# A change to a kernel

A Trainium2 kernel in raw Bass. Each change is traced through the code before it is run; then its result is given, and at the end why.

## The inputs

From the reference program:

~~~python
kernel_name = 'mk_xattn_seq_d1_seqx_r4_e59146'
_drawn_inputs = setup_inputs
def setup_inputs(seed: int=0):
    np.random.seed(seed)
    _w = jnp.asarray
    def _rec_inputs():
        import jax
        import jax.numpy as jnp
        _rk = jax.random.key(seed)
        x = -0.0002928 + 1 * jax.random.normal(jax.random.fold_in(_rk, 1), (8, 512, 256), jnp.float32)
        _lenS = 512 - jax.random.randint(jax.random.fold_in(_rk, 7), (8,), 0, max(1, 512 // 4) + 1, jnp.int32)
        _lenS2 = 1601 - jax.random.randint(jax.random.fold_in(_rk, 8), (8,), 0, max(1, 1601 // 4) + 1, jnp.int32)
        _ctx_1024P = jax.random.normal(jax.random.fold_in(_rk, 11), (8, 16, 256), jnp.float32)
        _ctx_1024c = jax.random.dirichlet(jax.random.fold_in(_rk, 511), 0.3 * jnp.ones((16,), jnp.float32), (8, 1601))
        _ctx_1024t = jnp.einsum('bsk,bkd->bsd', _ctx_1024c, _ctx_1024P)
        _ctx_1024t = _ctx_1024t * jax.lax.rsqrt(jnp.mean(jnp.square(_ctx_1024t)) + 1e-12) * 0.953939
        ctx_1024 = 4.13588e-05 + 0.999923 * (_ctx_1024t + 0.3 * jax.random.normal(jax.random.fold_in(_rk, 611), (8, 1601, 256), jnp.float32))
        return (x, ctx_1024)
    x, ctx_1024 = _rec_inputs()
    def _L0_xattn_setup():
        import jax, jax.numpy as jnp
        import numpy as np
        N_HEAD = 16
        Q_DIM = 256
        V_DIM = 256
        LN_EPS = 1e-05
        key = jax.random.key(seed)
        ks = jax.random.split(key, 13)
        b, lq, lv = (4, 256, 512)
        s_q = 1.0 / np.sqrt(Q_DIM)
        s_v = 1.0 / np.sqrt(V_DIM)
        return {'q': jax.random.normal(ks[0], (b, lq, Q_DIM), jnp.float32), 'k': jax.random.normal(ks[1], (b, lv, Q_DIM), jnp.float32), 'v': jax.random.normal(ks[2], (b, lv, V_DIM), jnp.float32), 'Wq': jax.random.normal(ks[3], (Q_DIM, Q_DIM), jnp.float32) * s_q, 'bq': jnp.zeros((Q_DIM,), jnp.float32), 'Wk': jax.random.normal(ks[4], (Q_DIM, Q_DIM), jnp.float32) * s_q, 'bk': jnp.zeros((Q_DIM,), jnp.float32), 'Wv': jax.random.normal(ks[5], (V_DIM, V_DIM), jnp.float32) * s_v, 'bv': jnp.zeros((V_DIM,), jnp.float32), 'Wo': jax.random.normal(ks[6], (V_DIM, V_DIM), jnp.float32) * s_v, 'bo': jnp.zeros((V_DIM,), jnp.float32), 'ln_g': jnp.ones((V_DIM,), jnp.float32), 'ln_b': jnp.zeros((V_DIM,), jnp.float32)}
    _L0_xattn_all = _L0_xattn_setup()
    _L0_xattn_in = {k: v for k, v in _L0_xattn_all.items() if k in ('Wq', 'bq', 'Wk', 'bk', 'Wv', 'bv', 'Wo', 'bo', 'ln_g', 'ln_b')}
    del _L0_xattn_all
    return {'x': x, 'ctx_1024': ctx_1024, 'L0_xattn_Wq': _L0_xattn_in['Wq'], 'L0_xattn_bq': _L0_xattn_in['bq'], 'L0_xattn_Wk': _L0_xattn_in['Wk'], 'L0_xattn_bk': _L0_xattn_in['bk'], 'L0_xattn_Wv': _L0_xattn_in['Wv'], 'L0_xattn_bv': _L0_xattn_in['bv'], 'L0_xattn_Wo': _L0_xattn_in['Wo'], 'L0_xattn_bo': _L0_xattn_in['bo'], 'L0_xattn_ln_g': _L0_xattn_in['ln_g'], 'L0_xattn_ln_b': _L0_xattn_in['ln_b']}
def setup_inputs(seed=0):
    import zlib
    import numpy as np
    out = dict(_drawn_inputs(seed))
    spreads = {'L0_xattn_bq': (0.0, 0.401),
     'L0_xattn_bk': (0.0, 0.8),
     'L0_xattn_bv': (0.0, 0.1),
     'L0_xattn_bo': (0.0, 0.1),
     'L0_xattn_ln_g': (1.0, 0.2),
     'L0_xattn_ln_b': (0.0, 0.1)}
    factors = {}
    for name, (base, spread) in spreads.items():
        noise = np.random.default_rng([zlib.crc32(name.encode()), seed]).standard_normal(out[name].shape)
        drawn = base * np.exp(spread * noise) if base else spread * noise
        out[name] = jnp.asarray(drawn.astype(out[name].dtype))
    for name, factor in factors.items():
        out[name] = (out[name] * factor).astype(out[name].dtype)
    return out
~~~

## The kernel

This version passes the check below. Parts that the changes do not touch are left out, as marked.

~~~python
from contextlib import ExitStack
import concourse.bass as bass
from concourse import mybir
F32 = mybir.dt.float32
F32R = mybir.dt.float32r
BF16 = mybir.dt.bfloat16
ALU = mybir.AluOpType
ACT = mybir.ActivationFunctionType
AX = mybir.AxisListType
P = 128
BANK = 512
BATCHES, QUERIES, DIM = 8, 512, 256
KEYS = 1601
HEADS, HD = 16, 16
LN_EPS = 1e-5
HALVES = DIM // P
GROUP = 4
GROUPS = HEADS // GROUP
PAIRS = GROUP // 2
QTILES = QUERIES // P
FULL = KEYS // P
REST = KEYS - FULL * P
KTILES = FULL + 1
WIDE = KEYS // BANK
EVEN = REST + REST % 2
KP = 1604
VW = HD + 1
SCALE = 1.0 / HD ** 0.5
assert QUERIES == BANK and KEYS == WIDE * BANK + REST and QTILES * EVEN <= BANK
HI, LO = 0, 1
PROD = 3 * HD
ROWS = PROD + 2
TILE = 64
PRODUCTS = [(HI, HI), (LO, HI), (HI, LO)]
KWIDE = [402, 402, 400, 400]
KFIRST = [sum(KWIDE[:j]) for j in range(4)]
KPIECES = len(KWIDE)
assert sum(KWIDE) == KP
VTILES = 2
VPIECES = -(-KTILES // VTILES)
PBUFS = 2
UNITS = BATCHES * GROUPS
TILES = UNITS * KTILES
IN_BATCH = GROUPS * KTILES
LEAD = 18
# ... lines 46 to 48 left out
RING = 4
assert TILES % 2 == 0
def period(u):
    items = []
    for p in range(PAIRS):
        items += [("Y", u, p, t, c, i) for t in range(QTILES) for c in range(WIDE) for i in range(2)]
        items += [("R", u, p, 0), ("R", u, p, 1)]
    return items
# ... lines 57 to 64 stand in the diff
           + [(24 + 2 * j, ("pv", j)) for j in range(VPIECES)]
           + [(38 + 2 * j, ("pk", 1, j)) for j in range(KPIECES)])
ENDING = ([(3 + t, ("o", t)) for t in range(QTILES)] + [(8, ("n", 0)), (9, ("n", 1))]
# ... lines 68 to 70 left out
class Plan:
    def __init__(self):
        self.items = []
        maxima = []
# ... lines 75 to 91 stand in the diff
                self.gaps[s, k] = self.extras(s) if what == "extra" else self.take_maxima(what)
        self.ending = self.add([of_batch(it, BATCHES - 1) for _, it in ENDING])
        assert self.taken == len(maxima) and not self.owed
        self.at = {it: n for n, it in enumerate(self.items)}
        self.dve_items = [n for n, it in enumerate(self.items) if it[0] not in BY_ACT]
        order = list(self.dve_items)
# ... lines 98 to 106 left out
        for n, it in enumerate(self.items):
            bank = min(range(RING), key=lambda i: -1 if last[i] is None else last[i])
# ... lines 109 to 112 left out
    def add(self, items):
        n = len(self.items)
        self.items += items
        return range(n, n + len(items))
    def take_maxima(self, count):
        items = []
        for it in self.maxima[self.taken:self.taken + count]:
            items.append(it)
            self.taken += 1
            for u in [u for u in self.owed if self.taken == self.owed[u]]:
                items.append(("m", u))
                del self.owed[u]
            if is_last_maxima(it):
                self.owed[it[1]] = min(self.taken + TURN_AT, len(self.maxima))
                if self.owed[it[1]] == self.taken:
                    items.append(("m", it[1]))
                    del self.owed[it[1]]
        return self.add(items)
    def extras(self, s):
        b, at = divmod(s, IN_BATCH)
        items = []
        if b:
            items += [of_batch(it, b - 1) for tile, it in ENDING if tile in (at, at + 1)]
# ... lines 136 to 142 stand in the diff
    vunits = nc.dram_tensor("vunits", [BATCHES, GROUPS, P, KTILES * GROUP * VW], F32, kind="Internal").ap()
    with ExitStack() as stack:
        def sb(name, shape, dt):
            return stack.enter_context(nc.sbuf_tensor(name, shape, dt))
        def sem(name):
            return stack.enter_context(nc.semaphore(name))
        ident = sb("ident", [P, P], F32)
        zero = sb("zero", [P, 1], F32)
# ... lines 151 to 156 stand in the diff
        x_in = sb("x_in", [P, HALVES, QUERIES], F32)
        ctx_in = sb("ctx_in", [P, HALVES, KP], F32)
        ctxT = [sb(f"ctxT{n}", [P, HALVES, KP], F32R) for n in (HI, LO)]
        xT = [sb(f"xT{n}", [P, HALVES, QUERIES], F32R) for n in (HI, LO)]
        whole = sb("whole", [P, KP], F32)
        high = sb("high", [P, KP], F32R)
        v_stage = sb("v_stage", [P, GROUPS, KTILES, GROUP, VW], F32)
        keys = [sb(f"keys{g}", [P, PAIRS, KP], F32R) for g in range(GROUPS)]
# ... lines 165 to 168 left out
        SHIFTS = 2 * PAIRS * QTILES
        neg = [sb(f"neg{n}", [P, SHIFTS], F32) for n in range(2)]
        negT = [[sb(f"negT{n}{part}", [SHIFTS, P], F32R) for part in (HI, LO)] for n in range(2)]
        def over(tensor, start, *dims):
            n = 1
            for d in dims:
                n *= d
            names = "abc"[:len(dims)]
            return tensor[:, start:start + n].rearrange(
                f"p ({' '.join(names)}) -> p {' '.join(names)}", **dict(zip(names, dims)))
        flat = probs[:, :, :].rearrange("p a b -> p (a b)")
        w_in = over(flat, 0, 3, HALVES, DIM)
        o_out = sb("o_out", [P, GROUPS, QUERIES], F32)
# ... lines 182 to 187 stand in the diff
        ctx_flat = ctx_in[:, :, :].rearrange("p h k -> p (h k)")
        o_norm = over(ctx_flat, 0, QTILES, HEADS, HD)
        o_normT = over(ctx_flat, QTILES * DIM, QTILES, HALVES, P)
        y = sb("y", [P, QTILES, DIM], F32)
        stats = sb("stats", [P, QTILES, 6], F32)
# ... lines 193 to 199 left out
        wv_loaded = sem("wv_loaded")
# ... lines 201 to 207 left out
        bv_spread = sem("bv_spread")
        bv_timed = sem("bv_timed")
        bias_made = sem("bias_made")
        keys_ones = [sem(f"keys_ones{g}") for g in range(GROUPS)]
        weights_hi = sem("weights_hi")
# ... lines 213 to 218 stand in the diff
        ctx_split = sem("ctx_split")
        q_high = sem("q_high")
        q_split = sem("q_split")
        k_high = [sem(f"k_high{m}") for m in range(HALVES)]
        k_split = [sem(f"k_split{m}") for m in range(HALVES)]
        first_q_written = [sem(f"first_q_written{m}") for m in range(HALVES)]
# ... lines 225 to 234 stand in the diff
        kq_loaded = [sem(f"kq_loaded{g}") for g in range(GROUPS)]
        v_loaded = [sem(f"v_loaded{g}") for g in range(GROUPS)]
        item_made = sem("item_made")
        dve_took = sem("dve_took")
        act_took = sem("act_took")
# ... lines 240 to 254 left out
        out_written = sem("out_written")
        last_scaled = sem("last_scaled")
# ... lines 257 to 264 stand in the diff
        def bank_of(n):
            return ring[plan.banks[n]]
        def took(n):
            return (plan.act_number if plan.items[n][0] in BY_ACT else plan.dve_number)[n] + 1
        block = stack.enter_context(nc.Block())
        @block.sync
        def _(sp):
            def load_x(b):
                sp.dma_start(x_in[:, :, :], xT_in[b].rearrange("(h p) q -> p h q", p=P)).then_inc(x_loaded, 16)
            def load_ctx(b):
                sp.dma_start(ctx_in[:, :, :], ctxT_in[b].rearrange("(h p) k -> p h k", p=P)).then_inc(ctx_loaded, 16)
            def store_first_q():
                for m in range(HALVES):
                    cols = slice(m * QUERIES, (m + 1) * QUERIES)
                    for part, src in ((HI, q_high0), (LO, q_whole0)):
                        sp.dma_start(qparts[0, 2 * m:2 * m + 2, :, :, part * HD:(part + 1) * HD, :].rearrange(
                            "g p i r q -> (g p i) r q"), src[:, cols]).then_inc(first_q_written[m], 16)
            def store_first_k():
                for part, src in ((HI, high_f32), (LO, whole[:, :])):
                    sp.dma_start(kparts[0, 0:2, :, :, part * HD:(part + 1) * HD, :].rearrange(
                        "g p i r k -> (g p i) r k"), src).then_inc(first_k_written, 16)
# ... lines 286 to 303 left out
            def place_shift(u):
                b, g = divmod(u, GROUPS)
                sp.wait_ge(dve_took, took(plan.at["m", u]))
                n = PAIRS * QTILES
                for i in range(2):
                    for half in (HI, LO):
                        row = TILE * i + PROD + half
                        sp.dma_start(qrys[g][row:row + 1, :, :].bitcast(F32).rearrange("o p (t j) -> o (p t) j", j=P),
                                     negT[u % 2][half][i * n:(i + 1) * n, :].bitcast(F32)
                                     ).then_inc(shift_placed[g], 16)
# ... lines 314 to 350 stand in the diff
            sp.wait_ge(v_written, 16)
            load_v(0, 0)
            place_shift(0)
            load_v(0, 1)
            sp.wait_ge(first_lo, 3)
            load_ctx(1)
            sp.wait_ge(k_written[1], 16 * KQ_STORES)
            sp.wait_ge(keys_ones[2], 1)
# ... lines 359 to 361 left out
            sp.wait_ge(keys_ones[3], 1)
# ... lines 363 to 365 left out
            for b in range(BATCHES - 1):
# ... lines 367 to 388 left out
                sp.wait_ge(act_took, took(plan.at["pv", n, VPIECES - 1]))
# ... lines 390 to 408 left out
        def _(pool):
# ... lines 410 to 413 left out
            pool.wait_ge(consts_cleared, 4)
            pool.affine_select(out=ident[:, :], in_=ident[:, :], compare_op=ALU.not_equal, fill=1.0, base=0,
# ... lines 416 to 422 stand in the diff
                pool.tensor_tensor(xT[HI][:, :, :], x_in[:, :, :], zero[:, 0:1].unsqueeze(2).to_broadcast([P, HALVES, QUERIES]),
                                   ALU.add).then_inc(x_split, 1)
                pool.wait_ge(x_split, CTX_STEPS * (n - 1) + 1)
# ... lines 426 to 432 stand in the diff
                pool.wait_ge(ctx_split, CTX_STEPS * (n - 1) + 1)
                pool.tensor_tensor(ctxT[LO][:, :, :], ctx_in[:, :, :], ctxT[HI][:, :, :].bitcast(F32), ALU.subtract
                                   ).then_inc(ctx_split, 1)
            def split_projection(before, width, made_high, made):
                pool.tensor_tensor(high[:, 0:width], whole[:, 0:width], zero[:, 0:1].to_broadcast([P, width]), ALU.add
                                   ).then_inc(made_high, 1)
                pool.wait_ge(made_high, before + 1)
                pool.tensor_tensor(whole[:, 0:width].bitcast(F32R), whole[:, 0:width], high_f32[:, 0:width],
                                   ALU.subtract).then_inc(made, 1)
                pool.wait_ge(made, before + 1)
            def store_q(b):
                for m in range(HALVES):
                    cols = slice(m * QUERIES, (m + 1) * QUERIES)
                    for part, src in ((HI, high_f32), (LO, whole)):
                        pool.dma_start(qparts[b, 2 * m:2 * m + 2, :, :, part * HD:(part + 1) * HD, :].rearrange(
                            "g p i r q -> (g p i) r q"), src[:, cols]).then_inc(q_written[m], 16)
            def store_k(b, m):
                place = (k_high0, k_whole0) if b == 0 else (high_f32, whole[:, :])
                for part, src in zip((HI, LO), place):
                    pool.dma_start(kparts[b, 2 * m:2 * m + 2, :, :, part * HD:(part + 1) * HD, :].rearrange(
                        "g p i r k -> (g p i) r k"), src).then_inc(k_written[m], 16)
            def residual(b):
                pool.dma_start(y[:, :, :], x[b].rearrange("(t p) d -> p t d", p=P)).then_inc(resid_loaded, 16)
                pool.wait_ge(resid_loaded, 16 * (b + 1))
                for t in range(QTILES):
                    pool.tensor_tensor(y[:, t, :], y[:, t, :], bo_row[:, :], ALU.add).then_inc(resid_ready, 1)
            def root(b):
                for t in range(QTILES):
                    base = NORM_STEPS * QTILES * b + 2 * t
                    pool.wait_ge(mv_ready, QTILES * b + t + 1)
                    pool.tensor_tensor(rstd[:, t, 0:1], mv[:, t, 1:2], eps[:, :], ALU.add).then_inc(norm_step, 1)
# ... lines 464 to 466 left out
            def scale_and_store(b):
                for t in range(QTILES):
                    base = NORM_STEPS * QTILES * b + 2 * QTILES + 2 * t
                    pool.wait_ge(z_ready, QTILES * b + t + 1)
                    pool.tensor_tensor(y[:, t, :], y[:, t, :], g_row[:, :], ALU.mult).then_inc(norm_step, 1)
                    pool.wait_ge(norm_step, base + 1)
# ... lines 473 to 482 stand in the diff
            pool.wait_ge(k_high[1], 1)
# ... lines 484 to 489 stand in the diff
                pool.wait_ge(act_took, took(plan.at["pq", n, HALVES - 1]))
                split_projection(b, HALVES * QUERIES, q_high, q_split)
# ... lines 492 to 497 left out
                for m in range(HALVES):
                    pool.wait_ge(act_took, took(plan.at["pk", n, m, KPIECES - 1]))
# ... lines 500 to 508 left out
            residual(b + 1)
            root(BATCHES - 1)
# ... lines 511 to 545 stand in the diff
                b = it[1]
                bank = bank_of(n)
                act.wait_ge(item_made, n + 1)
                if it[0] == "pq":
# ... lines 550 to 554 left out
                    act.activation(whole[:, m * QUERIES:(m + 1) * QUERIES], bank, ACT.Identity,
                                   bias=bq_col[:, m:m + 1]).then_inc(act_took, 1)
                elif it[0] == "pk":
# ... lines 558 to 564 left out
                    elif j == 0:
                        act.wait_ge(weights_lo, 2)
                    act.activation(dst[:, KFIRST[j]:KFIRST[j] + KWIDE[j]], bank[:, 0:KWIDE[j]], ACT.Identity,
                                   bias=bk_col[:, m:m + 1]).then_inc(act_took, 1)
                elif it[0] == "pv":
# ... lines 570 to 575 left out
                    for kt in range(VTILES * j, min(VTILES * (j + 1), KTILES)):
                        rows = P if kt < FULL else REST
                        i = kt - VTILES * j
                        last = act.activation(
                            v_stage[0:rows, :, kt, :, 0:HD],
                            bank[0:rows, i * DIM:(i + 1) * DIM].rearrange(
                                "p (g h d) -> p g h d", g=GROUPS, h=GROUP), ACT.Copy)
                    last.then_inc(act_took, 1)
                else:
                    i = it[2]
                    act.activation(o_normT[:, 2 * i:2 * i + 2, :, :].rearrange("p t h q -> p (t h q)"),
# ... lines 587 to 602 stand in the diff
                rows = P if s % KTILES < FULL else REST
                n = GROUP * s + h
                act.wait_ge(scores_ready, n + 1)
# ... lines 606 to 613 left out
            def copy_out(s):
# ... lines 615 to 618 left out
                if g == 0 and b:
                    act.wait_ge(item_made, plan.at["o", b - 1, QTILES - 1] + 1)
                act.activation(o_out[:, g, :], o_bank, ACT.Copy).then_inc(o_copied, 1)
# ... lines 622 to 638 left out
        def _(dve):
            dve.memset(o_bank, 0.0).then_inc(bank_cleared, 1)
            dve.memset(v_stage[:, :, :, :, :], 1.0).then_inc(v_ones, 1)
            dve.wait_ge(first_hi, 1)
            dve.tensor_tensor(xT[LO][:, :, :], x_in[:, :, :], xT[HI][:, :, :].bitcast(F32), ALU.subtract).then_inc(first_lo, 1)
# ... lines 644 to 669 stand in the diff
            dve.wait_ge(bias_made, 1)
            dve.memset(o_bank, 0.0).then_inc(bank_cleared, 1)
            def take(n):
                it = plan.items[n]
                bank = bank_of(n)
                dve.wait_ge(item_made, n + 1)
                if it[0] == "Y":
                    _, u, p, t, c, i = it
                    dve.tensor_reduce(mx[u % 2][:, i, p, t, c:c + 1], bank, AX.X, ALU.max).then_inc(dve_took, 1)
                elif it[0] == "R":
                    _, u, p, i = it
                    dve.tensor_reduce(mx[u % 2][:, i, p, :, WIDE],
                                      bank[:, 0:QTILES * EVEN].rearrange("p (t k) -> p t k", t=QTILES)[:, :, 0:REST],
                                      AX.X, ALU.max).then_inc(dve_took, 1)
                elif it[0] == "m":
# ... lines 685 to 688 left out
                    dve.tensor_copy(negT[u % 2][HI][:, :], bank[0:SHIFTS, 0:P]).then_inc(neg_high, 1)
                elif it[0] == "o":
# ... lines 691 to 694 left out
                    dve.reciprocal(rden[:, t, :], o[:, :, HD]).then_inc(rden_ready, 1)
                    dve.wait_ge(rden_ready, QTILES * b + t + 1)
                    dve.tensor_tensor(o_norm[:, t, :, :], o[:, :, 0:HD],
                                      rden[:, t, :].unsqueeze(2).to_broadcast([P, HEADS, HD]), ALU.mult
                                      ).then_inc(dve_took, 1)
                else:
                    _, b, t = it
                    dve.wait_ge(resid_ready, QTILES * b + t + 1)
                    dve.tensor_tensor(y[:, t, :], bank[:, 0:DIM], y[:, t, :], ALU.add).then_inc(dve_took, 1)
            def finish_turn(n):
                u = plan.items[n][1]
                dve.wait_ge(neg_high, u + 1)
                dve.tensor_tensor(negT[u % 2][LO][:, :], bank_of(n)[0:SHIFTS, 0:P],
                                  negT[u % 2][HI][:, :].bitcast(F32), ALU.subtract).then_inc(dve_took, 1)
            def negate(n):
                u = plan.items[n][1]
                dve.wait_ge(dve_took, took(n))
                dve.tensor_reduce(neg[u % 2][:, :], mx[u % 2][:, :, :, :, :].rearrange("p i h t c -> p (i h t) c"), AX.X,
                                  ALU.max, negate=True).then_inc(neg_ready, 1)
            def statistics(n):
                t = plan.items[n][2]
                dve.wait_ge(dve_took, took(n))
                dve.bn_stats(stats[:, t, :], y[:, t, :]).then_inc(stats_ready, 1)
            def aggregate(n):
                _, b, t = plan.items[n]
                dve.wait_ge(stats_ready, QTILES * b + t + 1)
                dve.bn_aggr(mv[:, t, :], stats[:, t, :]).then_inc(mv_ready, 1)
            def normalise(n):
                _, b, t = plan.items[n]
# ... lines 724 to 730 stand in the diff
            for i in range(len(order) + NORM_LAG):
                at_once = kind_at(i)[0] == "m"
                if is_last_maxima(kind_at(i - 1)) and at_once:
                    negate(order[i - 1])
                if i < len(order):
# ... lines 736 to 751 left out
            for t in range(QTILES):
                dve.wait_ge(last_scaled, t + 1)
                dve.tensor_tensor(y[:, t, :], y[:, t, :], b_row[:, :], ALU.add).then_inc(last_ready, 1)
        @block.tensor
        def _(pe):
            terms = [(k, pair) for k in range(HALVES) for pair in PRODUCTS]
            def item(n):
                it = plan.items[n]
                bank = bank_of(n)
                before = plan.waits[n]
                if before is not None:
                    pe.wait_ge(act_took if plan.items[before][0] in BY_ACT else dve_took, took(before))
# ... lines 764 to 772 stand in the diff
                    mm = pe.matmul(bank, qrys[g][rows, p, t * P:(t + 1) * P],
                                   keys[g][rows, p, c * BANK:(c + 1) * BANK], start=True, stop=True)
                elif it[0] == "R":
                    _, u, p, i = it
                    g = u % GROUPS
                    rows = slice(TILE * i, TILE * i + PROD)
                    for t in range(QTILES):
                        mm = pe.matmul(bank[:, t * EVEN:(t + 1) * EVEN], qrys[g][rows, p, t * P:(t + 1) * P],
                                       keys[g][rows, p, WIDE * BANK:WIDE * BANK + EVEN], start=True, stop=True)
                elif it[0] == "m":
                    u = it[1]
                    pe.wait_ge(neg_ready, u + 1)
                    mm = pe.transpose(bank[0:SHIFTS, 0:P], neg[u % 2][:, :], ident[:, :])
                elif it[0] == "pq":
# ... lines 787 to 789 left out
                    else:
                        pe.wait_ge(first_lo, 1)
                        pe.wait_ge(weights_lo, 1)
                    for k_mm, (k, (pw, px)) in enumerate(terms):
                        mm = pe.matmul(bank, wparts[pw][:, 0, k, m * P:(m + 1) * P], xT[px][:, k, :],
                                       start=(k_mm == 0), stop=(k_mm == len(terms) - 1))
                elif it[0] == "pk":
                    _, b, m, j = it
# ... lines 798 to 808 stand in the diff
                        pe.wait_ge(weights_lo, 2)
                    for kt in range(VTILES * j, min(VTILES * (j + 1), KTILES)):
                        w = P if kt < FULL else REST
                        i = kt - VTILES * j
                        for k_mm, (k, (pc, pw)) in enumerate(terms):
                            mm = pe.matmul(bank[0:w, i * DIM:(i + 1) * DIM],
                                           ctxT[pc][:, k, kt * P:kt * P + w], wparts[pw][:, 2, k, :],
                                           start=(k_mm == 0), stop=(k_mm == len(terms) - 1))
                elif it[0] == "o":
                    _, b, t = it
                    pe.wait_ge(o_copied, GROUPS * (b + 1))
                    for g in range(GROUPS):
                        mm = pe.transpose(bank[:, g * P:(g + 1) * P], o_out[:, g, t * P:(t + 1) * P], ident[:, :])
                elif it[0] == "n":
                    _, b, i = it
                    pe.wait_ge(dve_took, took(plan.at["o", b, 2 * i + 1]))
                    for j in range(2):
                        src = o_norm[:, 2 * i + j, :, :].rearrange("p h d -> p (h d)")
                        for h in range(HALVES):
                            mm = pe.transpose(bank[:, (j * HALVES + h) * P:(j * HALVES + h + 1) * P],
                                              src[:, h * P:(h + 1) * P], ident[:, :])
                else:
                    _, b, t = it
                    pe.wait_ge(act_took, took(plan.at["n", b, t // 2]))
                    for h in range(HALVES):
                        mm = pe.matmul(bank[:, 0:DIM], o_normT[:, t, h, :], wo[:, h, :],
# ... lines 835 to 839 left out
            def scores(s, h):
# ... lines 841 to 849 left out
                rows = slice(TILE * i, TILE * i + ROWS)
                pe.matmul(s_bank[n % SBANKS][0:w, :], keys[g][rows, p, kt * P:kt * P + w], qrys[g][rows, p, :],
                          start=True, stop=True).then_inc(scores_ready, 1)
            def times_v(s):
# ... lines 854 to 857 left out
                pe.wait_ge(probs_ready, GROUP * (s + 1))
# ... lines 859 to 863 left out
                for h in range(GROUP):
                    mm = pe.matmul(o_bank[32 * h:32 * h + VW, :], vals[g][0:w, kt, h, :],
                                   probs[0:w, s % PBUFS, h * BANK:(h + 1) * BANK],
                                   start=(kt == 0), stop=(kt == KTILES - 1))
                mm.then_inc(pv_done, 1)
            pe.wait_ge(ident_made, 1)
            for n in plan.first:
                item(n)
            pe.wait_ge(bank_cleared, 1)
            pe.wait_ge(bv_spread, 1)
            pe.wait_ge(wo_loaded, 16)
# ... lines 875 to 883 stand in the diff
                items(s, 0)
                items(s, 1)
# ... lines 886 to 904 left out
def kernel(**inputs):
# ... lines 906 to 908 left out
    nc = bacc.Bacc("TRN2", target_bir_lowering=False, num_devices=1)
    laid = {"xT": np.ascontiguousarray(np.swapaxes(inputs["x"], 1, 2))}
# ... lines 911 to 916 stand in the diff
    arrays, args = {}, []
    for name, a in laid.items():
# ... lines 919 to 924 left out
~~~

## The check

Each version is built for the chip and then run in the instruction-level simulator with its race detector on. The run must end, and the outputs must be finite and agree with the reference within bounds. A version can fail by a data race, a semaphore race, a deadlock, NaN or inf, wrong values, a read of memory that it has not written, or a refusal by the build. The simulator fills memory that was never written with NaN and refuses most reads of bytes that still belong to an earlier tile.

## Change 1, to the kernel above

~~~diff
--- before.py
+++ after.py
@@ -57,8 +57,8 @@
 def is_last_maxima(it):
     return it[0] == "R" and it[2:] == (PAIRS - 1, 1)
 LAST_TURN = ("m", UNITS - 1)
-BY_ACT = ("pq", "pk", "pv", "n")
-FIRST_VALUES, FIRST_MAXIMA = 3, 6
+BY_ACT = ("pq", "pk", "gk", "pv", "n")
+SOON, MAXIMA_SOON, MAXIMA_LATER = 2 * KPIECES, 2, 4
 GAPS = [(1, "extra", 1, 1), (1, 1, 1, 2)]
 PROJECT = ([(1 + m, ("pq", m)) for m in range(HALVES)]
            + [(16 + 2 * j, ("pk", 0, j)) for j in range(KPIECES)]
@@ -75,17 +75,15 @@
         for u in range(UNITS):
             maxima += period(u)
         self.maxima, self.taken, self.owed = maxima, 0, {}
-        self.first = self.add([("pq", 0, m) for m in range(HALVES)] + [("pk", 0, 0, j) for j in range(KPIECES)])
-        later = [("pv", 0, j) for j in range(VPIECES)] + [("pk", 0, 1, j) for j in range(KPIECES)]
-        self.second = self.add(later[:FIRST_VALUES])
-        later = later[FIRST_VALUES:]
-        self.ahead = range(len(self.items), len(self.items))
-        for n in range(0, len(period(0)) + LEAD, FIRST_MAXIMA):
-            self.take_maxima(min(FIRST_MAXIMA, len(period(0)) + LEAD - n))
-            self.add(later[:1])
-            later = later[1:]
-        assert not later
-        self.ahead = range(self.ahead.start, len(self.items))
+        self.first = self.add([("pq", 0, m) for m in range(HALVES)] + [("fk", 0, j) for j in range(KPIECES)])
+        later = ([("pk", 0, 0, j) for j in range(KPIECES)] + [("gk", 0, j) for j in range(KPIECES)]
+                 + [("pk", 0, 1, j) for j in range(KPIECES)] + [("pv", 0, j) for j in range(VPIECES)])
+        start = len(self.items)
+        for n, it in enumerate(later):
+            self.take_maxima(MAXIMA_SOON if n < SOON else MAXIMA_LATER)
+            self.add([it])
+        self.take_maxima(len(period(0)) + LEAD - self.taken)
+        self.ahead = range(start, len(self.items))
         self.gaps = {}
         for s in range(TILES):
             for k, what in enumerate(GAPS[s % 2]):
@@ -136,7 +134,7 @@
         if b < BATCHES - 1:
             items += [of_batch(it, b + 1) for tile, it in PROJECT if tile in (at, at + 1)]
         return self.add(items)
-def xattn_kernel(nc, xT_in, ctxT_in, x, Wq, bq, Wk, bk, Wv, bv, Wo, bo, ln_g, ln_b, out):
+def xattn_kernel(nc, xT_in, ctxT_in, bk_rows_in, x, Wq, bq, Wk, bk, Wv, bv, Wo, bo, ln_g, ln_b, out):
     plan = Plan()
     kparts = nc.dram_tensor("kparts", [BATCHES, GROUPS, PAIRS, 2, 2 * HD, KP], F32, kind="Internal").ap()
     qparts = nc.dram_tensor("qparts", [BATCHES, GROUPS, PAIRS, 2, 2 * HD, QUERIES], F32, kind="Internal").ap()
@@ -151,6 +149,7 @@
         wo = sb("wo", [P, HALVES, DIM], F32)
         wparts = [sb(f"wparts{n}", [P, 3, HALVES, DIM], F32R) for n in (HI, LO)]
         bq_col, bk_col, bv_col = (sb(n, [P, HALVES], F32) for n in ("bq_col", "bk_col", "bv_col"))
+        bk_rows = sb("bk_rows", [P, PAIRS], F32)
         bo_row, g_row, b_row = (sb(n, [P, DIM], F32) for n in ("bo_row", "g_row", "b_row"))
         minus_half = sb("minus_half", [P, 1], F32)
         eps = sb("eps", [P, 1], F32)
@@ -182,6 +181,9 @@
         o_flat = o_out[:, :, :].rearrange("p g q -> p (g q)")
         q_whole0, q_high0 = o_flat[:, 0:2 * QUERIES], o_flat[:, 2 * QUERIES:4 * QUERIES]
         k_whole0, k_high0 = flat[:, 0:KP], flat[:, 2048:2048 + KP]
+        pair_whole = flat[:, 2048:2048 + KP]
+        last_keys = keys[GROUPS - 1][:, :, :].rearrange("p a k -> p (a k)")
+        wk_rows = [over(last_keys, part * HALVES * PAIRS * P, HALVES, PAIRS, P) for part in (HI, LO)]
         bv_wide = over(vals[GROUPS - 1][:, :, :, :].rearrange("p t h w -> p (t h w)"), 0, HALVES, P)
         rden = sb("rden", [P, QTILES, HEADS], F32)
         high_f32 = high[:, :].bitcast(F32)
@@ -213,6 +215,14 @@
         weights_lo = sem("weights_lo")
         x_loaded = sem("x_loaded")
         ctx_loaded = sem("ctx_loaded")
+        first_ctx_loaded = [sem(f"first_ctx_loaded{n}") for n in range(2)]
+        rows_bias_loaded = sem("rows_bias_loaded")
+        rows_hi = sem("rows_hi")
+        rows_lo = sem("rows_lo")
+        pair_high = sem("pair_high")
+        pair_low = sem("pair_low")
+        first_q_placed = [sem(f"first_q_placed{p}") for p in range(PAIRS)]
+        first_ones_placed = sem("first_ones_placed")
         first_hi = sem("first_hi")
         first_lo = sem("first_lo")
         x_split = sem("x_split")
@@ -225,10 +235,9 @@
         first_k_written = sem("first_k_written")
         first_q_high = sem("first_q_high")
         first_q_low = sem("first_q_low")
+        first_k_made = sem("first_k_made")
         first_k_high = sem("first_k_high")
         first_k_low = sem("first_k_low")
-        first_high_placed = sem("first_high_placed")
-        first_low_placed = sem("first_low_placed")
         q_written = [sem(f"q_written{m}") for m in range(HALVES)]
         k_written = [sem(f"k_written{m}") for m in range(HALVES)]
         v_written = sem("v_written")
@@ -257,8 +266,8 @@
         last_ready = sem("last_ready")
         last_written = sem("last_written")
         KQ_DMAS = 8
-        FIRST_RUNS_Q = [(HI, 0), (LO, HD), (HI, 2 * HD)]
-        FIRST_DMAS_HI, FIRST_DMAS_LO = 2 * GROUP, 4 * GROUP
+        FIRST_RUNS_Q = [(HI, 0), (HI, 2 * HD), (LO, HD)]
+        FIRST_DMAS_Q = 2 * len(FIRST_RUNS_Q)
         KQ_STORES = 2
         CTX_STEPS = 2
         NORM_STEPS = 4
@@ -314,37 +323,40 @@
             load_x(0)
             for n, w in enumerate((Wq, Wk)):
                 sp.dma_start(w_in[:, n], w.rearrange("(h p) n -> p h n", p=P)).then_inc(weights_loaded, 16)
-            with nc.allow_non_contiguous_dma("three columns of biases"):
+            with nc.allow_non_contiguous_dma("columns of biases"):
                 for t, v in ((bq_col, bq), (bk_col, bk), (bv_col, bv)):
                     sp.dma_start(t[:, :], v.rearrange("(h p) -> p h", p=P)).then_inc(columns_loaded, 16)
-            load_ctx(0)
+                sp.dma_start(bk_rows[:, :], bk_rows_in).then_inc(rows_bias_loaded, 16)
             sp.dma_start(w_in[:, 2], Wv.rearrange("(h p) n -> p h n", p=P)).then_inc(wv_loaded, 16)
             sp.dma_start(wo[:, :, :], Wo.rearrange("(h p) n -> p h n", p=P)).then_inc(wo_loaded, 16)
-            sp.wait_ge(first_q_high, HALVES)
-            sp.wait_ge(first_q_low, 1)
             for p in range(PAIRS):
-                for i in range(2):
-                    src = slice((PAIRS * p + i) * HD, (PAIRS * p + i + 1) * HD)
-                    for part, to in FIRST_RUNS_Q:
+                for part, to in FIRST_RUNS_Q:
+                    if part == HI:
+                        sp.wait_ge(first_q_high, 1)
+                    else:
+                        sp.wait_ge(first_q_low, 1)
+                    for i in range(2):
+                        src = slice((PAIRS * p + i) * HD, (PAIRS * p + i + 1) * HD)
                         rows = slice(TILE * i + to, TILE * i + to + HD)
                         sp.dma_start(qrys[0][rows, p, :].bitcast(F32),
                                      (q_high0 if part == HI else q_whole0)[src, 0:QUERIES]
-                                     ).then_inc(first_low_placed, 16)
+                                     ).then_inc(first_q_placed[p], 16)
+            sp.wait_ge(first_q_high, HALVES)
+            store_first_q()
             sp.wait_ge(first_k_low, KPIECES)
-            sp.wait_ge(keys_ones[0], 1)
-            for p in range(PAIRS):
-                for i in range(2):
-                    src = slice((PAIRS * p + i) * HD, (PAIRS * p + i + 1) * HD)
-                    rows = slice(TILE * i + 2 * HD, TILE * i + 3 * HD)
-                    sp.dma_start(keys[0][rows, p, :].bitcast(F32), whole[src, :]).then_inc(first_low_placed, 16)
             store_first_k()
-            store_first_q()
             sp.wait_ge(first_lo, 1)
             load_x(1)
+            sp.wait_ge(dve_took, took(plan.at["fk", 0, KPIECES - 1]))
+            sp.wait_ge(pair_low, 2 * KPIECES)
+            sp.wait_ge(keys_ones[1], 1)
+            for i in range(2):
+                rows = slice(TILE * i + PROD, TILE * i + ROWS)
+                sp.dma_start(keys[0][rows, :, :].bitcast(F32), keys[1][rows, :, :].bitcast(F32)
+                             ).then_inc(first_ones_placed, 16)
             for m in range(HALVES):
                 sp.wait_ge(first_q_written[m], 16 * KQ_STORES)
             sp.wait_ge(first_k_written, 16 * KQ_STORES)
-            sp.wait_ge(keys_ones[1], 1)
             load_kq(0, 1)
             sp.wait_ge(act_took, took(plan.at["pv", 0, VPIECES - 1]))
             store_v(0)
@@ -416,7 +428,7 @@
                                pattern=[[-1, P]], channel_multiplier=1).then_inc(ident_made, 1)
             for t, v in ((bo_row, bo), (g_row, ln_g), (b_row, ln_b)):
                 pool.dma_start(t[:, :], v.partition_broadcast(P)).then_inc(rows_loaded, 16)
-            for g in range(GROUPS):
+            for g in range(1, GROUPS - 1):
                 pool.memset(keys[g][:, :, :].bitcast(F32), 1.0).then_inc(keys_ones[g], 1)
             def split_x(n):
                 pool.wait_ge(x_loaded, 16 * (n + 1))
@@ -426,7 +438,7 @@
                 pool.tensor_tensor(xT[LO][:, :, :], x_in[:, :, :], xT[HI][:, :, :].bitcast(F32), ALU.subtract
                                    ).then_inc(x_split, 1)
             def split_ctx(n):
-                pool.wait_ge(ctx_loaded, 16 * (n + 1))
+                pool.wait_ge(ctx_loaded, 16 * n)
                 pool.tensor_tensor(ctxT[HI][:, :, :], ctx_in[:, :, :],
                                    zero[:, 0:1].unsqueeze(2).to_broadcast([P, HALVES, KP]), ALU.add
                                    ).then_inc(ctx_split, 1)
@@ -473,10 +485,18 @@
                     pool.tensor_tensor(y[:, t, :], y[:, t, :], b_row[:, :], ALU.add).then_inc(norm_step, 1)
                     pool.wait_ge(norm_step, base + 2)
                     pool.dma_start(out[b, t * P:(t + 1) * P, :], y[:, t, :]).then_inc(out_written, 16)
-            pool.wait_ge(bias_made, 1)
-            residual(0)
-            pool.wait_ge(act_took, took(plan.at["pq", 0, HALVES - 1]))
-            split_x(1)
+            for j in range(KPIECES):
+                cols = slice(KFIRST[j], KFIRST[j] + KWIDE[j])
+                pool.wait_ge(act_took, took(plan.at["pk", 0, 0, j]))
+                pool.tensor_tensor(whole[:, cols].bitcast(F32R), whole[:, cols], high_f32[:, cols], ALU.subtract
+                                   ).then_inc(first_k_low, 1)
+            for j in range(KPIECES):
+                cols = slice(KFIRST[j], KFIRST[j] + KWIDE[j])
+                pool.wait_ge(act_took, took(plan.at["gk", 0, j]))
+                for i in range(2):
+                    rows = slice(TILE * i + 2 * HD, TILE * (i + 1))
+                    pool.tensor_tensor(keys[0][rows, 1, cols], pair_whole[rows, cols],
+                                       keys[0][rows, 1, cols].bitcast(F32), ALU.subtract).then_inc(pair_low, 1)
             pool.wait_ge(act_took, took(plan.at["pk", 0, 1, KPIECES - 1]))
             pool.tensor_tensor(k_high0.bitcast(F32R), k_whole0, zero[:, 0:1].to_broadcast([P, KP]), ALU.add
                                ).then_inc(k_high[1], 1)
@@ -484,6 +504,10 @@
             pool.tensor_tensor(k_whole0.bitcast(F32R), k_whole0, k_high0, ALU.subtract).then_inc(k_split[1], 1)
             pool.wait_ge(k_split[1], 1)
             store_k(0, 1)
+            pool.memset(keys[GROUPS - 1][:, :, :].bitcast(F32), 1.0).then_inc(keys_ones[GROUPS - 1], 1)
+            pool.wait_ge(bias_made, 1)
+            residual(0)
+            split_x(1)
             split_ctx(1)
             for b in range(BATCHES - 1):
                 n = b + 1
@@ -511,35 +535,52 @@
             pool.wait_ge(out_written, 16 * QTILES * (BATCHES - 1))
         @block.scalar
         def _(act):
+            for n in range(2):
+                cols = slice(n * KP // 2, (n + 1) * KP // 2)
+                act.dma_start(ctx_in[:, :, cols], ctxT_in[0].rearrange("(h p) k -> p h k", p=P)[:, :, cols]
+                              ).then_inc(first_ctx_loaded[n], 16)
             act.wait_ge(x_loaded, 16)
             act.activation(xT[HI][:, :, :], x_in[:, :, :], ACT.Copy).then_inc(first_hi, 1)
             act.wait_ge(weights_loaded, 16 * 2)
             act.activation(wparts[HI][:, 0:2, :, :], w_in[:, 0:2], ACT.Copy).then_inc(weights_hi, 1)
-            act.wait_ge(ctx_loaded, 16)
-            for j in range(0, KPIECES, 2):
-                cols = slice(KFIRST[j], KFIRST[j] + 2 * KWIDE[j])
+            act.wait_ge(weights_hi, 1)
+            for h in range(HALVES):
+                act.activation(wk_rows[HI][:, h, :, :].rearrange("p a (i r d) -> p (a i) r d", i=2, r=4),
+                               wparts[HI][:, 1, h, 0:GROUP * HD].bitcast(F32).rearrange("p (a d) -> p a d", d=HD)
+                               .unsqueeze(2).to_broadcast([P, GROUP, 4, HD]), ACT.Copy).then_inc(rows_hi, 1)
+            for n in range(2):
+                cols = slice(n * KP // 2, (n + 1) * KP // 2)
+                act.wait_ge(first_ctx_loaded[n], 16)
                 act.activation(ctxT[HI][:, :, cols], ctx_in[:, :, cols], ACT.Copy).then_inc(first_hi, 1)
-            act.wait_ge(wv_loaded, 16)
-            act.activation(wparts[HI][:, 2, :, :], w_in[:, 2], ACT.Copy).then_inc(weights_hi, 1)
             act.wait_ge(columns_loaded, 16 * 3)
+            act.wait_ge(rows_bias_loaded, 16)
             def take_first(n):
                 it = plan.items[n]
-                m = it[2]
+                bank = bank_of(n)
                 act.wait_ge(item_made, n + 1)
                 if it[0] == "pq":
+                    m = it[2]
                     cols = slice(m * QUERIES, (m + 1) * QUERIES)
-                    act.activation(q_high0[:, cols].bitcast(F32R), bank_of(n), ACT.Identity, bias=bq_col[:, m:m + 1]
+                    act.activation(q_high0[:, cols].bitcast(F32R), bank, ACT.Identity, bias=bq_col[:, m:m + 1]
                                    ).then_inc(first_q_high, 1)
-                    act.activation(q_whole0[:, cols], bank_of(n), ACT.Identity, bias=bq_col[:, m:m + 1]
+                    act.activation(q_whole0[:, cols], bank, ACT.Identity, bias=bq_col[:, m:m + 1]
+                                   ).then_inc(act_took, 1)
+                    return
+                j = it[-1]
+                cols = slice(KFIRST[j], KFIRST[j] + KWIDE[j])
+                if it[0] == "fk":
+                    act.activation(keys[0][:, 0, cols], bank[:, 0:KWIDE[j]], ACT.Identity, bias=bk_rows[:, 0:1]
+                                   ).then_inc(first_k_made, 1)
+                elif it[0] == "gk":
+                    act.activation(keys[0][:, 1, cols], bank[:, 0:KWIDE[j]], ACT.Identity, bias=bk_rows[:, 1:2]
+                                   ).then_inc(pair_high, 1)
+                    act.activation(pair_whole[:, cols], bank[:, 0:KWIDE[j]], ACT.Identity, bias=bk_rows[:, 1:2]
                                    ).then_inc(act_took, 1)
                 else:
-                    j = it[3]
-                    cols = slice(KFIRST[j], KFIRST[j] + KWIDE[j])
-                    if j == 0:
-                        act.wait_ge(first_lo, 3)
-                    act.activation(high[:, cols], bank_of(n)[:, 0:KWIDE[j]], ACT.Identity, bias=bk_col[:, m:m + 1]
+                    m = it[2]
+                    act.activation(high[:, cols], bank[:, 0:KWIDE[j]], ACT.Identity, bias=bk_col[:, m:m + 1]
                                    ).then_inc(first_k_high, 1)
-                    act.activation(whole[:, cols], bank_of(n)[:, 0:KWIDE[j]], ACT.Identity, bias=bk_col[:, m:m + 1]
+                    act.activation(whole[:, cols], bank[:, 0:KWIDE[j]], ACT.Identity, bias=bk_col[:, m:m + 1]
                                    ).then_inc(act_took, 1)
             def take(n):
                 it = plan.items[n]
@@ -587,16 +628,13 @@
                                    bank, ACT.Copy).then_inc(act_took, 1)
             for n in plan.first:
                 take_first(n)
-            act.wait_ge(first_k_high, KPIECES)
-            act.wait_ge(keys_ones[0], 1)
-            for p in range(PAIRS):
-                for i in range(2):
-                    src = slice((PAIRS * p + i) * HD, (PAIRS * p + i + 1) * HD)
-                    for to in (0, HD):
-                        rows = slice(TILE * i + to, TILE * i + to + HD)
-                        act.dma_start(keys[0][rows, p, :].bitcast(F32), high_f32[src, :]).then_inc(first_high_placed, 16)
-            for n in list(plan.second) + list(plan.ahead):
-                if plan.items[n][0] in BY_ACT:
+            act.wait_ge(wv_loaded, 16)
+            act.activation(wparts[HI][:, 2, :, :], w_in[:, 2], ACT.Copy).then_inc(weights_hi, 1)
+            for n in plan.ahead:
+                it = plan.items[n]
+                if it[0] == "gk" or it[:3] == ("pk", 0, 0):
+                    take_first(n)
+                elif it[0] in BY_ACT:
                     take(n)
             act.wait_ge(k_written[1], 16 * KQ_STORES)
             def exps(s, h):
@@ -644,26 +682,35 @@
             dve.wait_ge(weights_hi, 1)
             dve.tensor_tensor(wparts[LO][:, 0:2, :, :], w_in[:, 0:2], wparts[HI][:, 0:2, :, :].bitcast(F32), ALU.subtract
                               ).then_inc(weights_lo, 1)
-            for j in range(0, KPIECES, 2):
-                cols = slice(KFIRST[j], KFIRST[j] + 2 * KWIDE[j])
-                dve.wait_ge(first_hi, 2 + j // 2)
-                made = dve.tensor_tensor(ctxT[LO][:, :, cols], ctx_in[:, :, cols],
-                                         ctxT[HI][:, :, cols].bitcast(F32), ALU.subtract)
-                made.then_inc(first_lo, 1)
-            dve.wait_ge(first_lo, 3)
+            dve.wait_ge(weights_lo, 1)
+            for h in range(HALVES):
+                dve.tensor_copy(wk_rows[LO][:, h, :, :].rearrange("p a (i r d) -> p (a i) r d", i=2, r=4),
+                                wparts[LO][:, 1, h, 0:GROUP * HD].bitcast(F32).rearrange("p (a d) -> p a d", d=HD)
+                                .unsqueeze(2).to_broadcast([P, GROUP, 4, HD])).then_inc(rows_lo, 1)
             dve.wait_ge(columns_loaded, 16 * 3)
             dve.tensor_copy(bv_wide, bv_col[:, :].unsqueeze(2).to_broadcast([P, HALVES, P])).then_inc(bv_spread, 1)
-            dve.wait_ge(bv_spread, 1)
+            for n in range(2):
+                cols = slice(n * KP // 2, (n + 1) * KP // 2)
+                dve.wait_ge(first_hi, 2 + n)
+                dve.tensor_tensor(ctxT[LO][:, :, cols], ctx_in[:, :, cols], ctxT[HI][:, :, cols].bitcast(F32),
+                                  ALU.subtract).then_inc(first_lo, 1)
             dve.wait_ge(act_took, took(plan.at["pq", 0, HALVES - 1]))
             dve.tensor_tensor(q_whole0.bitcast(F32R), q_whole0, q_high0, ALU.subtract).then_inc(first_q_low, 1)
+            dve.wait_ge(rows_bias_loaded, 16)
+            for j in range(KPIECES):
+                n = plan.at["fk", 0, j]
+                cols = slice(KFIRST[j], KFIRST[j] + KWIDE[j])
+                dve.wait_ge(item_made, n + 1)
+                dve.wait_ge(first_k_made, j + 1)
+                for i in range(2):
+                    rows = slice(TILE * i + 2 * HD, TILE * (i + 1))
+                    made = dve.scalar_tensor_tensor(
+                        out=keys[0][rows, 0, cols], in0=bank_of(n)[rows, 0:KWIDE[j]], scalar=bk_rows[rows, 0:1],
+                        in1=keys[0][rows, 0, cols].bitcast(F32), op0=ALU.add, op1=ALU.subtract)
+                made.then_inc(dve_took, 1)
             dve.wait_ge(weights_hi, 2)
             dve.tensor_tensor(wparts[LO][:, 2, :, :], w_in[:, 2], wparts[HI][:, 2, :, :].bitcast(F32), ALU.subtract
                               ).then_inc(weights_lo, 1)
-            for j in range(KPIECES):
-                cols = slice(KFIRST[j], KFIRST[j] + KWIDE[j])
-                dve.wait_ge(act_took, took(plan.at["pk", 0, 0, j]))
-                dve.tensor_tensor(whole[:, cols].bitcast(F32R), whole[:, cols], high_f32[:, cols], ALU.subtract
-                                  ).then_inc(first_k_low, 1)
             dve.wait_ge(rows_loaded, 16 * 3)
             dve.wait_ge(bv_timed, 1)
             dve.tensor_tensor(bo_row[:, :], o_bank[:, 0:DIM], bo_row[:, :], ALU.add).then_inc(bias_made, 1)
@@ -724,7 +771,7 @@
                 dve.wait_ge(norm_step, NORM_STEPS * QTILES * b + 2 * t + 2)
                 dve.tensor_scalar(y[:, t, :], y[:, t, :], mv[:, t, 0:1], rstd[:, t, 1:2],
                                   ALU.subtract, ALU.mult).then_inc(z_ready, 1)
-            order = plan.dve_items
+            order = [n for n in plan.dve_items if plan.items[n][0] != "fk"]
             kinds = [plan.items[n] for n in order]
             def kind_at(i):
                 return kinds[i] if 0 <= i < len(kinds) else ("none",)
@@ -764,9 +811,13 @@
                 if it[0] == "Y":
                     _, u, p, t, c, i = it
                     b, g = divmod(u, GROUPS)
-                    if it[1:] == (0, 0, 0, 0, 0):
-                        pe.wait_ge(first_high_placed, 16 * FIRST_DMAS_HI)
-                        pe.wait_ge(first_low_placed, 16 * FIRST_DMAS_LO)
+                    if u == 0:
+                        if (t, c, i) == (0, 0, 0):
+                            pe.wait_ge(first_q_placed[p], 16 * FIRST_DMAS_Q)
+                        if p == 0 and t == 0 and i == 0:
+                            pe.wait_ge(dve_took, took(plan.at["fk", 0, min(c + 1, KPIECES - 1)]))
+                        elif (t, c, i) == (0, 0, 0):
+                            pe.wait_ge(pair_low, 2 * KPIECES)
                     elif it[2:] == (0, 0, 0, 0):
                         pe.wait_ge(kq_loaded[g], 16 * KQ_DMAS * (b + (g > 0)))
                     rows = slice(TILE * i, TILE * i + PROD)
@@ -798,11 +849,21 @@
                     if b:
                         pe.wait_ge(ctx_split, CTX_STEPS * b)
                     else:
-                        pe.wait_ge(first_lo, 2 + j // 2)
+                        pe.wait_ge(first_lo, 3)
                     cols = slice(KFIRST[j], KFIRST[j] + KWIDE[j])
                     for k_mm, (k, (pw, px)) in enumerate(terms):
                         mm = pe.matmul(bank[:, 0:KWIDE[j]], wparts[pw][:, 1, k, m * P:(m + 1) * P],
                                        ctxT[px][:, k, cols], start=(k_mm == 0), stop=(k_mm == len(terms) - 1))
+                elif it[0] in ("fk", "gk"):
+                    j = it[2]
+                    p = 0 if it[0] == "fk" else 1
+                    pe.wait_ge(rows_hi, HALVES)
+                    pe.wait_ge(rows_lo, HALVES)
+                    pe.wait_ge(first_lo, 2 + j // 2)
+                    cols = slice(KFIRST[j], KFIRST[j] + KWIDE[j])
+                    for k_mm, (k, (pw, px)) in enumerate(terms):
+                        mm = pe.matmul(bank[:, 0:KWIDE[j]], wk_rows[pw][:, k, p, :], ctxT[px][:, k, cols],
+                                       start=(k_mm == 0), stop=(k_mm == len(terms) - 1))
                 elif it[0] == "pv":
                     _, b, j = it
                     if b == 0 and j == 0:
@@ -875,9 +936,10 @@
             for h in range(HALVES):
                 mm = pe.matmul(o_bank[:, 0:DIM], bv_wide[:, h, :], wo[:, h, :], start=(h == 0), stop=(h == HALVES - 1))
             mm.then_inc(bv_timed, 1)
-            for n in list(plan.second) + list(plan.ahead):
+            for n in plan.ahead:
                 item(n)
             pe.wait_ge(bank_cleared, 2)
+            pe.wait_ge(first_ones_placed, 16 * 2)
             for s in range(0, TILES, 2):
                 scores(s, 0)
                 scores(s, 1)
@@ -911,6 +973,8 @@
     ctxT = np.zeros((BATCHES, DIM, KP), dtype=inputs["ctx_1024"].dtype)
     ctxT[:, :, 0:KEYS] = np.swapaxes(inputs["ctx_1024"], 1, 2)
     laid["ctxT"] = ctxT
+    bk = np.asarray(inputs["L0_xattn_bk"])[0:GROUP * HD].reshape(PAIRS, 2, 1, HD)
+    laid["bk_rows"] = np.ascontiguousarray(np.broadcast_to(bk, (PAIRS, 2, 4, HD)).reshape(PAIRS, P).T)
     for name in _INS:
         if name != "ctx_1024":
             laid[name] = np.ascontiguousarray(inputs[name])
~~~

### Trace

1. The diff in order.
   - Constants: `"gk"` joins `BY_ACT`; `SOON` = 8, `MAXIMA_SOON` = 2, `MAXIMA_LATER` = 4.
   - Plan: `first` becomes pq, pq and four `fk`; `later` is 4 pk(0,0), 4 gk, 4 pk(0,1), then the pv items, each preceded by maxima.
   - Operands: input `bk_rows_in`, tensor `bk_rows` [128, 2], and views `pair_whole` (over probs) and `wk_rows` (over `keys[3]`).
   - Semaphores: `first_ctx_loaded`, `rows_*`, `pair_*`, `first_q_placed`, `first_ones_placed`, `first_k_made`.
   - SP: q runs placed per pair; ones rows of `keys[0]` copied from `keys[1]`; the k placements removed.
   - Pool: memsets cover only `keys[1]` and `keys[2]`, with `keys[3]` later; `split_ctx` waits on 16n; `first_k_low` and `pair_low` work is added; residual and `split_x` move later.
   - ACT: loads ctx in two halves, builds `wk_rows[HI]`, splits ctx at `n * KP // 2`, and writes `keys[0]` directly.
   - DVE: `wk_rows[LO]`, ctx low halves, and `fk` lows; `order` skips fk.
   - PE: new waits for u == 0, new items `fk`/`gk`, and a wait on `first_ones_placed`.
   - Host: `bk_rows` is laid out.

2. Row layout. Output column of `wk_rows` for pair a is 64i + 16r + d, four copies of head 2a+i. ACT writes high parts to all 128 rows of `keys[0][:, 0, cols]`. DVE rewrites rows 32..63 and 96..127 with whole minus high. Keys therefore hold HI, HI, LO at 0, 16, 32. `FIRST_RUNS_Q` puts q HI at 0 and 32 and q LO at 16. The products are hi·hi, hi·lo and lo·hi, the three wanted. The host bias has order pair, i, copy, d, transposed to [128, 2], which matches.

3. Is `wk_rows` legal and alive? Each part is 2·2·128 = 512 elements, so both fill 1024 of the 3208 in `keys[3]`, an F32R tensor. The `keys[3]` memset follows `act_took` of pk(0,1,3) on Pool. PE made that item after every gk, so readers are finished. That access is ordered.

4. Can PE stall on `pair_low` before gk is made? `period(0)` has 24 Y and 2 R for pair 0. Before the last gk, 8·2 = 16 maxima are placed, fewer than 26. The first pair-1 Y is maximum 27, placed with pk(0,1,2): after n=8 the count is 20, after n=9 it is 24, at n=10 it runs 25..28. All gk precede it. Pool needs only act_took of pk(0,0,j) and gk, and adds 2 increments per piece, 8 in all, equal to `2 * KPIECES`. No cycle there.

5. Pair-0 Y columns against fk pieces. The pieces end at 402, 804, 1204, 1604. c=0 needs 512 and waits for fk 1; c=1 needs 1024 and waits for fk 2; c=2 needs 1536 and waits for fk 3. The R items read 1536..1537, after that. The DVE increment sits on the i=1 instruction, so both halves precede it in the strict FIFO queue.

6. `fk` bank sharing: ACT reads the bank, then DVE waits `first_k_made` j+1 before reading the same bank. The two PSUM reads do not overlap in time. DVE's one PSUM input is in0; in1, scalar and out are SBUF from partition 32 or 96. Legal.

7. `pair_whole` is flat[2048:3652], while `w_in` is flat[0:1536], so no overlap. `k_high0` shares its bytes, but Pool writes that only after its own `pair_low` reads, on the same partitions of the same cores. pk(0,1) writes over `w_in` after `act.wait_ge(weights_lo, 2)`. That increment comes from DVE after the fk loop, whose inputs were already issued. It holds.

8. Ones rows: DMA sources are rows 48,49 and 112,113 of `keys[1]` after `keys_ones[1]`; destinations are written after the fk and pair_low waits, and PE waits 32. `load_kq(0, 1)` follows on SP, touching `keys[1]`; whether it writes rows 48/49 lies in lines left out.

9. ctx split boundaries. ACT and DVE now use
   `cols = slice(n * KP // 2, (n + 1) * KP // 2)`.
   With KP = 1604 that is 0..801 and 802..1603. The removed code used `KFIRST[j]` to `KFIRST[j] + 2 * KWIDE[j]`, that is 0..803 and 804..1603. PE's fk still waits
   `pe.wait_ge(first_lo, 2 + j // 2)`.
   - j=0: value 2, columns 0..401, inside half 0.
   - j=1: value 2, columns 402..803. Columns 802 and 803 belong to half 1, whose low part is announced by `first_lo` = 3.
   - j=2 and j=3: value 3, everything written.

10. Does another line close j=1? The fk items are the third to sixth of the plan (pq, pq, fk0, fk1, ...). With `RING` = 4, fk1 is the fourth item and takes a fresh bank, so it needs no take of an earlier item. `rows_hi` and `rows_lo` concern weights. `first_lo` = 2 comes from DVE after `first_hi` = 2, before DVE waits for `first_hi` = 3, so no knowledge of ACT's half 1 reaches PE. The pq items wait for x only. Nothing orders PE's reads of `ctxT[HI][:, k, 802:804]` and `ctxT[LO][:, k, 802:804]` behind the writes by ACT and DVE.

11. What appears? The first fk1 matmul reads `ctxT[HI]` through column 803. ACT may have finished half 1 while DVE subtracted half 0 and PE ran fk0's six matmuls, but no semaphore says so. The low half is later still, and may be unwritten at the third product. Either way the write and read are concurrent by the semaphores on every schedule.

12. Other uses: gk1 has the same formula, but follows pk(0,0,0), which waits `first_lo` 3 on the in-order PE. `load_ctx(1)` waits `first_lo` 3, and `split_ctx(1)` waits 16, the first load counted on `ctx_loaded`. Those hold.

13. Weighing: the certain fault is the two-column gap at 802..803 between the 802 split and the 804 piece edge. It is a missing order, independent of timing. Reading unwritten bytes is the timing-dependent face of the same gap and ranks second. The forecast is a data race on `ctxT`, at fk piece 1.

Verdict before the run: it fails with a data race (chance of passing: 4 in 100).

### Result

The version failed with a data race.

~~~text
RaceCondition: Single-core race (core 0)
READ(ctxT0) without proper synchronization with prior op WRITE(ctxT0) which is Activation instruction #8, but this READ is only synchronized with Activation instructions through #7.
Prior Instruction I-1288 : ACT Activation wait:S[first_ctx_loaded1]>=16 out=[dt.float32r@ctxT0_set+802:[[3208, 128], [1604, 2], [1, 802]]] in=[dt.float32@ctx_in_set+802:[[3208, 128], [1604, 2], [1, 802]], 0, 1, 0] func=ActivationFunctionType.Copy  update:S[first_hi]++1
Current Instruction I-9584 :  PE Matmult wait:S[first_lo]>=2 out=[dt.float32@psum_set+3072:[[4096, 128], [1, 402]]] in=[dt.float32r@ctxT0_set+402:[[3208, 128], [1, 402]], dt.float32r@keys3_set:[[3208, 128], [1, 128]]] start_tensor_calc=True stop_tensor_calc=False tile_size=(128, 128) tile_position=(0, 0) 
~~~

## Trying a fix

Steps 9 and 10 found this fault. The prior write of `ctxT0_set+802` is ACT's half 1; the current read, 402 columns from 402, is fk1 behind `first_lo` >= 2. The cut must be 804 for load, high and low alike.

~~~diff
--- before.py
+++ after.py
@@ -537,5 +537,5 @@
         def _(act):
             for n in range(2):
-                cols = slice(n * KP // 2, (n + 1) * KP // 2)
+                cols = slice(KFIRST[2 * n], KFIRST[2 * n] + 2 * KWIDE[2 * n])
                 act.dma_start(ctx_in[:, :, cols], ctxT_in[0].rearrange("(h p) k -> p h k", p=P)[:, :, cols]
                               ).then_inc(first_ctx_loaded[n], 16)
@@ -550,5 +550,5 @@
                                .unsqueeze(2).to_broadcast([P, GROUP, 4, HD]), ACT.Copy).then_inc(rows_hi, 1)
             for n in range(2):
-                cols = slice(n * KP // 2, (n + 1) * KP // 2)
+                cols = slice(KFIRST[2 * n], KFIRST[2 * n] + 2 * KWIDE[2 * n])
                 act.wait_ge(first_ctx_loaded[n], 16)
                 act.activation(ctxT[HI][:, :, cols], ctx_in[:, :, cols], ACT.Copy).then_inc(first_hi, 1)
@@ -691,5 +691,5 @@
             dve.tensor_copy(bv_wide, bv_col[:, :].unsqueeze(2).to_broadcast([P, HALVES, P])).then_inc(bv_spread, 1)
             for n in range(2):
-                cols = slice(n * KP // 2, (n + 1) * KP // 2)
+                cols = slice(KFIRST[2 * n], KFIRST[2 * n] + 2 * KWIDE[2 * n])
                 dve.wait_ge(first_hi, 2 + n)
                 dve.tensor_tensor(ctxT[LO][:, :, cols], ctx_in[:, :, cols], ctxT[HI][:, :, cols].bitcast(F32),
~~~

The halves become 0..803 and 804..1603 at all three places, so fk0 and fk1 read only what `first_lo` = 2 announces, and each ACT half reads only its own load. No count or size changes. The main risk is a second fault hidden behind this early stop. `split_ctx(1)` now precedes pv in Pool's own waits, but SP issues `load_ctx(1)` only after the last pv is taken, so that order holds. Left-out waits keep some doubt. Chance of passing: 85 in 100.

The patched version failed with a data race.

~~~text
RaceCondition: Serialization hazard (Pool instruction with Q7 core 2 reading SBUF partitions 32-47 then Pool instruction with Q7 core 0 reading SBUF partitions 32-47): the earlier instruction is Pool instruction #19 and engine Pool is only synchronized with Pool instructions through #10 when the current instruction issues; two Q7 cores both reading, or both writing, the same 16 SBUF partitions at the same time can corrupt data and hang the Pool engine (seen on trn2 hardware). Make the Pool engine wait for the earlier instruction's completion before it issues the current one.
Earlier instruction:
I-683 :  PL TensorTensor wait:S[act_took]>=6 out=[dt.float32r@whole_set+1204:[[1604, 128], [1, 400]]] in=[dt.float32@whole_set+1204:[[1604, 128], [1, 400]], dt.float32@high_set+1204:[[1604, 128], [1, 400]]] op=AluOpType.subtract  update:S[first_k_low]++1
Current instruction:
[cut]
~~~

### A second try, on top of the first

The first fault is gone; another that it hid now shows. Pool's #19 is the fourth `first_k_low` subtract, columns 1204..1603 over 128 partitions, so its core 2 serves partitions 32-47. The current instruction is cut; likely it is the first `pair_low` subtract of the change: with i = 0 its operands start at partition 32, so its core 0 serves 32-47. Between them stands only the `act_took` wait for gk0, which proves nothing about #19. The repair has to supply Pool's own completion wait: `first_k_low` at `KPIECES`, between the loops. The same slip threatens the way back: `k_high0` restarts at partition 0. There `pair_low` 8 reaches Pool only indirectly, through PE's wait before the first pair-1 Y; an explicit wait for `2 * KPIECES` is added.

~~~diff
--- before.py
+++ after.py
@@ -491,4 +491,5 @@
                 pool.tensor_tensor(whole[:, cols].bitcast(F32R), whole[:, cols], high_f32[:, cols], ALU.subtract
                                    ).then_inc(first_k_low, 1)
+            pool.wait_ge(first_k_low, KPIECES)
             for j in range(KPIECES):
                 cols = slice(KFIRST[j], KFIRST[j] + KWIDE[j])
@@ -498,4 +499,5 @@
                     pool.tensor_tensor(keys[0][rows, 1, cols], pair_whole[rows, cols],
                                        keys[0][rows, 1, cols].bitcast(F32), ALU.subtract).then_inc(pair_low, 1)
+            pool.wait_ge(pair_low, 2 * KPIECES)
             pool.wait_ge(act_took, took(plan.at["pk", 0, 1, KPIECES - 1]))
             pool.tensor_tensor(k_high0.bitcast(F32R), k_whole0, zero[:, 0:1].to_broadcast([P, KP]), ALU.add
~~~

Each wait counts increments that earlier Pool instructions supply: four, then eight, so neither can block for ever. The first stands outside its loop only if the indentation is kept, as it is here. Completion of the fourth subtract also covers the two earlier memsets, since every core works in order. The `pair_low` subtracts among themselves keep cores 0 and 1 on fixed partitions. What remains is a further hidden fault in the later schedule or in left-out lines. Chance of passing: 84 in 100.

The patched version passed the check.

The last run confirms the cut at 804 and Pool's wait on `first_k_low`; the patched version was not run on a chip. The patch cures both faults. The second message is cut before its current instruction, which is inferred: in the work that follows Pool's #19, the `pair_low` subtractions with i = 0 put core 0 on partitions 32-47, and the first of them comes next. It gives up Pool's freedom to start `pair_low` work before its last `first_k_low` subtract ends. The wait on `pair_low` was not tested alone and repeats an order that already held. "No count or size changes" is false for the halves: 802 and 802 columns became 804 and 800. "Fixed partitions" is not exact either: core 0 alternates between 32-47 and 96-111, and core 1 between 48-63 and 112-127; what holds is that each partition keeps its core.

## Why change 1 failed

The rule comes from the code and from the Trainium skill's overview, which says that engines run in parallel and synchronize only through semaphores: a count vouches only for the writes ordered before its increments. Before the change the context was cut at `KFIRST[j] + 2 * KWIDE[j]`, a piece edge, so the value 2 covered piece 1. A chip could be harmed too, by stale or unwritten values in two columns; not run.

The second fault falls under another rule. In a Pool compute instruction the Q7 cores are counted from the operand's start partition, so a new start gives the same partitions to another core. The Trainium skill's GPSIMD page says that consecutive Pool instructions are no barrier between cores. Before the change, DVE made the `first_k_low` subtractions and no `pair_low` work existed.

The trace in hindsight. Steps 9 and 10 decided the first fault. No step looked for the second.

Step 7 is false: "on the same partitions of the same cores". Cores count from the operand's start, so partition 32 is core 0's in the `pair_low` subtraction (start 32) and core 2's in the `k_high0` write (start 0). The reason fails, but the order holds by another route: PE waits `pair_low` 8 at the first pair-1 Y, which precedes pk(0,1,3), and Pool waits `act_took` of that item before the `k_high0` write. The same miscount, one loop earlier, is the second fault, where no such route exists.

Step 5 is false: "1536..1537". `REST` is 65 and `EVEN` 66, so R reads 1536..1601, still behind fk 3.

Step 10 is false: "The pq items wait for x only". They also have `pe.wait_ge(weights_lo, 1)`.

Step 8 leaned on left-out lines. The patched version's pass finds no fault in steps 4, 6 and 8.

To carry over. When a producer's split points are rewritten, compute both edge lists in columns and check each consumer piece against the semaphore value it waits for.
